# A change to a kernel

A Trainium2 kernel in raw Bass. Each change is traced through the code before it is run; then its result is given, and at the end why.

## The inputs

From the reference program:

~~~python
kernel_name = 'mk_flamingo_gated_d1_seqx_r2_ee2f4d'
~~~

The reference program's inputs, by name, type and shape:

~~~text
x: float32 [2, 2048, 512]
ctx_1024: float32 [2, 77, 512]
g_xattn: float32 [1]
g_ffn: float32 [1]
L0_xattn_Wq: float32 [512, 512]
L0_xattn_bq: float32 [512]
L0_xattn_Wk: float32 [512, 512]
L0_xattn_bk: float32 [512]
L0_xattn_Wv: float32 [512, 512]
L0_xattn_bv: float32 [512]
L0_xattn_Wo: float32 [512, 512]
L0_xattn_bo: float32 [512]
L0_ffn_w1: float32 [2048, 512]
L0_ffn_b1: float32 [2048]
L0_ffn_w2: float32 [512, 2048]
L0_ffn_b2: float32 [512]
~~~

## The kernel

This version passes the check below. Parts that the changes do not touch are left out, as marked.

~~~python
from contextlib import ExitStack
import concourse.bass as bass
from concourse import mybir
F32 = mybir.dt.float32
F32R = mybir.dt.float32r
BF16 = mybir.dt.bfloat16
INT8 = mybir.dt.int8
ALU = mybir.AluOpType
ACT = mybir.ActivationFunctionType
AX = mybir.AxisListType
P = 128
D = 512
KD = D // P
HEADS = 16
DK = D // HEADS
B = 2
S = 2048
NK = 77
F = 2048
MF = F // P
CH = 512
TT = CH // P
NT = B * S // P
NC = B * S // CH
PAIRS = HEADS // 2
GROUPS = HEADS // 4
# ... lines 27 to 32 left out
MAGIC = 1.5 * 2.0**23
# ... lines 34 to 37 left out
def idle_turns(nc, sh, bank, n):
    for _ in range(n):
        nc.tensor.transpose(sh.ps[:, bank, 0:P], sh.ident[:], sh.ident[:])
def program(nc, x, x_t, ctx_t, wq_t, wk_t, wv_t, wo_t, bq, bk, bv, bo, w1_t, b1, w2_t, b2, g_xattn, g_ffn,
            eye, group_ones, out):
    with ExitStack() as whole:
        def keep(name, shape, dt=F32):
            return whole.enter_context(nc.sbuf_tensor(name, shape, dt))
        def sem(name):
            return whole.enter_context(nc.semaphore(name))
        sh = Shared()
        sh.x1 = keep("x1", [P, NT, D])
        sh.w1_i8 = keep("w1_i8", [P, KD, F], INT8)
        sh.ident = keep("ident", [P, P])
        sh.b1 = keep("b1_sb", [P, MF])
        sh.gate = keep("gate", [P, 2])
        sh.mean2 = keep("mean2", [P, NT])
        sh.rstd2 = keep("rstd2", [P, NT])
        sh.amax2 = keep("amax2", [P, NT])
        sh.sw1 = keep("sw1", [P, 1])
        sh.sw2 = keep("sw2", [P, 1])
        sh.x1_out = sem("x1_out")
        sh.h_in = [[sem(f"h_in{s}_{q}") for q in range(MF // MQ)] for s in range(2)]
        sh.h_in_kept = [[sem(f"h_in_kept{s}_{q}") for q in range(MF // MQ)] for s in range(2)]
        sh.x1_in = [sem(f"x1_in{s}") for s in range(2)]
        sh.ps = whole.enter_context(nc.psum_tensor("ps", [P, 8, 512], F32))
        sh.x1_dram = nc.dram_tensor("x1_dram", [NC, P, TT, D], F32, kind="Internal").ap()
        sh.h_dram = nc.dram_tensor("h_dram", [NC - KEPT, P, MF, CH], F32, kind="Internal").ap()
        with ExitStack() as early:
            sh.w1_q = early.enter_context(nc.sbuf_tensor("w1_q", [P, KD, F], BF16))
# ... lines 68 to 85 left out
        with ExitStack() as mlp:
            sh.h_q0 = mlp.enter_context(nc.sbuf_tensor("h_q0", [P, MF, CH], BF16))
            sh.w2_q = mlp.enter_context(nc.sbuf_tensor("w2_q", [P, MF, D], BF16))
            sh.h_sb = mlp.enter_context(nc.sbuf_tensor("h_sb", [P, 2, MF // MQ, MQ, CH], F32))
            sh.xo = mlp.enter_context(nc.sbuf_tensor("xo", [P, 2, TT, D], F32))
            sh.b2 = mlp.enter_context(nc.sbuf_tensor("b2_sb", [P, D], F32))
            sh.hmax = mlp.enter_context(nc.sbuf_tensor("hmax", [P, NC // 2 * MF + 1], F32))
            hidden(nc, sem, sh, w2_t, b2)
            output(nc, sem, sh, out)
def attention(nc, sem, sh, x, x_t, ctx_t, wq_t, wk_t, wv_t, wo_t, bq, bk, bv, bo, w1_t, b1, g_xattn, g_ffn,
              eye, group_ones):
    ps, x1, prob, v = sh.ps, sh.x1, sh.prob, sh.v
# ... lines 98 to 100 left out
    LAST = NC - 1
    with ExitStack() as own:
# ... lines 103 to 131 left out
        flat_x1 = x1[:, :, :].rearrange("p t d -> p (t d)")
        flat_c = c_sb[:, :, :].rearrange("p g n -> p (g n)")
        RAW_T = 2 * TT
        W1_T = NT - KD * F // D
        wq_raw = prob[:, 2:4, :].rearrange("p s n -> p (s n)").rearrange("p (k n) -> p k n", k=KD)
        wo_raw = sh.w1_i8[:, :, :].rearrange("p k f -> p (k f)").bitcast(F32).rearrange("p (k n) -> p k n", k=KD)
        wk_raw = x1[:, RAW_T:RAW_T + KD, :]
        wv_raw = x1[:, RAW_T + KD:RAW_T + 2 * KD, :]
# ... lines 140 to 144 left out
        W0, W1, BC, BS = 4, 5, 6, 7
# ... lines 146 to 206 left out
        rsum_on = sem("rsum_on")
# ... lines 208 to 213 left out
        x1_on = sem("x1_on")
# ... lines 215 to 222 left out
        normal_on = sem("normal_on")
        def batch(c):
            return c // (NC // B)
        def first_bank(t):
            return (W0, W1, BC, BS)[t]
# ... lines 228 to 235 left out
        def row_bank(n):
            return BS if n == 1 else BC
# ... lines 238 to 243 left out
        with nc.Block() as block:
            @block.sync
            def _(sp):
# ... lines 247 to 250 left out
                def load_x(c):
# ... lines 252 to 255 left out
                    sp.dma_start(x1[:, c * TT:(c + 1) * TT, :], x_v[c]).then_inc(x_in, 16)
                def load_xt(n, k):
                    if n == 1 and k < 2:
                        sp.wait_ge(xt_mm, TT)
                    elif k < 2:
# ... lines 261 to 264 left out
                def store_x1(c):
                    sp.wait_ge(x1_on, TT * c + TT)
                    if c:
                        sp.wait_ge(x1_out, 16 * c)
                    sp.dma_start(sh.x1_dram[c], x1[:, c * TT:(c + 1) * TT, :]).then_inc(x1_out, 16)
                sp.dma_start(sh.ident[:], eye).then_inc(ident_in, 16)
                for t in range(TT):
                    sp.dma_start(x1[:, t, :], x_v[0][:, t, :]).then_inc(x0_in[t], 16)
# ... lines 273 to 292 left out
                for i in range(1, NC):
                    n = i + 1
                    if n < NC:
# ... lines 296 to 301 left out
                    if i == 2:
                        for c in range(W1_T // TT + 1, NC):
# ... lines 304 to 310 left out
            def _(pe):
                def transposes(t):
                    pe.wait_ge(xn_on, t + 1)
                    for k in range(KD):
                        mm = nc.tensor.transpose(ps[:, first_bank(t), k * P:(k + 1) * P],
                                                 xr[:, t % 2, k * P:(k + 1) * P], sh.ident[:])
                    mm.then_inc(xt_mm, 1)
                def row_turn(n):
# ... lines 319 to 321 left out
                    for t in range(TT):
                        mm = nc.tensor.transpose(ps[:, row_bank(n), t * P:(t + 1) * P],
                                                 rstd1[:, t:t + 1].to_broadcast([P, P]), sh.ident[:])
                    mm.then_inc(row_mm, 1)
                def weight_means():
# ... lines 327 to 329 left out
                    for j, (w, k) in enumerate(terms):
                        mm = nc.tensor.matmul(ps[:, BC, :], sh.pick[:, GROUPS:GROUPS + 1].to_broadcast([P, P]),
                                              w[:, k, :], start=(j == 0), stop=(j == len(terms) - 1))
                    mm.then_inc(wmean_mm, 1)
                def project_q(c, m):
                    if m >= 2:
                        pe.wait_ge(q_lo_on, KD * c + m - 1)
                    elif c >= 2:
                        pe.wait_ge(x1_on, TT * (c - 2) + m + 1)
                    elif c == 1:
# ... lines 340 to 342 left out
                    for j, (w, r, k) in enumerate(terms):
# ... lines 344 to 350 left out
                        mm = nc.tensor.matmul(ps[:, W0 if m % 2 == 0 else W1, :], w[:, k, m * P:(m + 1) * P],
                                              r[:, k, :], start=(j == 0), stop=(j == len(terms) - 1))
                    mm.then_inc(q_mm, 1)
                def scores_by_token(c, m):
# ... lines 355 to 359 left out
                    for t in range(TT):
                        mm = nc.tensor.matmul(ps[:, t, 0:4 * NK], q_hi[:, m, t * P:(t + 1) * P],
                                              k_hi[:, 4 * m:4 * m + 4, :].rearrange("p h n -> p (h n)"),
                                              start=True, stop=True)
                    mm.then_inc(smax_mm, 1)
                def transpose_max(c):
# ... lines 366 to 368 left out
                    elif c < LAST:
# ... lines 370 to 372 left out
                    for t in range(TT):
                        mm = nc.tensor.transpose(ps[:, BC, t * P:(t + 1) * P], neg_max[:, t, :], sh.ident[:])
                    mm.then_inc(nmt_mm, 1)
                def scores_by_key(c, g):
# ... lines 377 to 388 left out
                    for r in range(4):
                        rows = slice(DK * r, DK * (r + 1))
                        mm = nc.tensor.matmul(ps[0:NK, r, :], sh.pick[rows, g:g + 1].to_broadcast([DK, NK]),
                                              neg_max_t[rows, :], start=False, stop=True)
                        if r % 2:
                            mm.then_inc(s_mm, 1)
                def values(c, g):
# ... lines 396 to 400 left out
                    for r in range(4):
                        h = 4 * g + r
                        mm = nc.tensor.matmul(ps[DK * r:DK * (r + 1), BC, :], v[:, batch(c), h * DK:(h + 1) * DK],
                                              prob[:, (h // 2) % SLOTS, (h % 2) * CH:(h % 2 + 1) * CH],
                                              start=True, stop=True)
                    mm.then_inc(av_mm, 1)
                def sums(c, g):
                    if g == 0:
                        pe.wait_ge(rsum_on, c)
                    for r in range(4):
                        h = 4 * g + r
                        mm = nc.tensor.matmul(ps[DK * r:DK * (r + 1), BS, :], sh.ones_g[:, g, :],
                                              prob[:, (h // 2) % SLOTS, (h % 2) * CH:(h % 2 + 1) * CH],
                                              start=(g == 0), stop=(g == GROUPS - 1))
                    mm.then_inc(sum_mm, 1)
                def project_out(c, t, begin, end):
# ... lines 417 to 419 left out
                    for j in range(begin, end):
# ... lines 421 to 425 left out
                        mm = nc.tensor.matmul(ps[:, bank, :], a[:, k, t * P:(t + 1) * P], w[:, k, :],
                                              start=(j == 0), stop=(j == len(terms) - 1))
                    if end == len(terms):
                        mm.then_inc(o_mm, 1)
                def project_v(b, ks):
                    pe.wait_ge(v_in, 48)
                    for k in ks:
                        mm = nc.tensor.matmul(ps[0:NK, BC + b, :], ctx_sb[:, k, b * NK:(b + 1) * NK],
                                              wv_raw[:, k, :], start=(k == 0), stop=(k == KD - 1))
                    if KD - 1 in ks:
                        mm.then_inc(v_mm, 1)
                def project_k(m):
                    pe.wait_ge(k_in, 64)
                    for k in range(KD):
                        mm = nc.tensor.matmul(ps[:, m, 0:B * NK], wk_raw[:, k, m * P:(m + 1) * P], ctx_sb[:, k, :],
                                              start=(k == 0), stop=(k == KD - 1))
                    mm.then_inc(k_mm, 1)
# ... lines 443 to 470 left out
                def step(i):
# ... lines 472 to 499 left out
                    else:
                        idle_turns(nc, sh, W1, 16)
                    scores_by_key(i, 1)
                    values(i, 0)
                    sums(i, 0)
                    if older:
                        pe.wait_ge(x1_on, TT * (i - 2) + 3)
                    project_out(i - 1, 0, 0, 3)
                    scores_by_key(i, 2)
                    values(i, 1)
                    sums(i, 1)
                    if i == 1:
                        pe.wait_ge(w1max_on, KD + 1)
                        nc.tensor.transpose(ps[:, W1, 0:P], wmax[:, 0:1].to_broadcast([P, P]),
                                            sh.ident[:]).then_inc(w1max_mm, 1)
                    project_out(i - 1, 0, 3, ALL)
                    scores_by_key(i, 3)
                    if i == 1:
                        pe.wait_ge(w1max_on, KD + 2)
                    if older:
                        pe.wait_ge(x1_on, TT * (i - 2) + 4)
                    project_out(i - 1, 1, 0, 6 if i == LAST else ALL)
                    values(i, 2)
                    sums(i, 2)
                def last_steps():
                    values(LAST, GROUPS - 1)
                    sums(LAST, GROUPS - 1)
                    project_out(LAST - 1, 1, 6, ALL)
                    pe.wait_ge(x1_on, TT * (LAST - 1) + 1)
                    project_out(LAST - 1, 2, 0, ALL)
                    pe.wait_ge(c_on, GROUPS * NC)
                    project_out(LAST - 1, 3, 0, ALL)
                    hi, lo = c_parts(LAST)
                    pe.wait_ge(exp_on, PAIRS * NC)
                    first_half = [(k, t) for k in range(KD // 2) for t in range(TT)]
                    second_half = [(k, t) for t in range(TT) for k in range(KD // 2, KD)]
                    for k, t in first_half + second_half:
                        if t == 0:
                            pe.wait_ge(c_lo_on, GROUPS * LAST + k + 1)
                        for a, w in ((hi, wo_hi), (hi, wo_lo), (lo, wo_hi)):
                            mm = nc.tensor.matmul(ps[:, t, :], a[:, k, t * P:(t + 1) * P], w[:, k, :],
                                                  start=(k == 0 and a is hi and w is wo_hi),
# ... lines 542 to 548 stand in the diff
                transposes(1)
                project_k(0)
                transposes(2)
                transposes(3)
                for m in range(1, GROUPS):
                    project_k(m)
                first_step()
                pe.wait_ge(w_lo_on, 2 * KD)
                for i in range(1, NC):
                    step(i)
                last_steps()
            @block.scalar
            def _(act):
                def split_k(b):
                    if b:
                        act.wait_ge(s_mm, PAIRS * (NC // B))
                        act.wait_ge(k_split, b)
                        act.wait_ge(k_kept, 1)
                        src = sh.k_t1[:, :, :]
                    else:
                        act.wait_ge(k_biased, GROUPS)
                        act.wait_ge(k_zeroed, 1)
                        src = k_t[:, :, 0:NK]
                    for r in range(4):
                        hi = k_hi[DK * r:DK * (r + 1), :, :].rearrange("p (g r) n -> p g r n", r=4)[:, :, r, :]
                        nc.scalar.copy(hi, src[DK * r:DK * (r + 1)]).then_inc(k_split_hi, 1)
                def first_high(t):
                    act.wait_ge(xt_mm, t + 1)
                    nc.scalar.copy(xt_hi[:, :, t * P:(t + 1) * P],
                                   ps[:, first_bank(t), :].rearrange("p (k n) -> p k n", k=KD)
                                   ).then_inc(xt_hi_on, 1)
                def row_copy(n):
                    act.wait_ge(row_mm, n)
                    if n >= 2:
                        act.wait_ge(q_scaled, scaled_count(n - 1, KD - 1))
                    nc.scalar.copy(row[:], ps[:, row_bank(n), :]).then_inc(row_on, 1)
                def xt_high(n, k):
                    act.wait_ge(q_mm, KD * n)
                    act.wait_ge(xr_in[k % 2], xr_value(n, k))
                    nc.scalar.copy(xt_hi[:, k, :], xr[:, k % 2, :]).then_inc(xt_hi_on, 1)
                def q_high(c, m):
# ... lines 590 to 593 left out
                    nc.scalar.activation(q_hi[:, m, :], ps[:, W0 if m % 2 == 0 else W1, :], ACT.Identity,
                                         bias=sh.bq[:, m:m + 1]).then_inc(q_hi_on, 1)
# ... lines 596 to 606 left out
                def c_copy(c, g):
# ... lines 608 to 610 left out
                    elif g == 2:
# ... lines 612 to 614 left out
                def c_high(c, g):
                    act.wait_ge(cn_on, GROUPS * c + g + 1)
                    if c == LAST:
                        act.wait_ge(q_mm, KD * NC)
                    elif c:
                        act.wait_ge(o_mm, TT * c)
                    nc.scalar.copy(c_parts(c)[0][:, g, :], c_sb[:, g, :]).then_inc(c_hi_on, 1)
                def centre2(c, t):
# ... lines 623 to 625 left out
                    nc.scalar.activation(cen[:], x1[:, n_, :], ACT.Identity, bias=mv2[:, t, 0:1],
                                         scale=-1.0).then_inc(ln2_cen, 1)
                def round_w1(k):
                    act.wait_ge(w1max_on, KD + 3)
                    nc.scalar.activation(w1_raw[:, k, :], w1_raw[:, k, :], ACT.Copy, bias=MAGIC,
                                         scale=wmax[:, 2:3]).then_inc(w1_rounded, 1)
                def first_step():
                    for m in range(KD):
# ... lines 634 to 640 left out
                        if m == 0:
                            act.wait_ge(wmean_mm, 1)
                            nc.scalar.activation(wq_mean[:], ps[:, BC, :], ACT.Copy,
                                                 scale=1.0 / D).then_inc(wmean_on, 1)
# ... lines 645 to 664 left out
                def step(i):
                    n = i + 1
                    older, nxt = i >= 2, n < NC
# ... lines 668 to 704 left out
                def last_steps():
# ... lines 706 to 711 left out
                    for t in range(TT):
                        act.wait_ge(ln2_aggr, TT * LAST + t + 1)
                        nc.scalar.activation(c_sb[:, t, :], x1[:, TT * LAST + t, :], ACT.Identity,
                                             bias=mv2[:, t, 0:1], scale=-1.0).then_inc(tail_cen, 1)
# ... lines 716 to 727 left out
                for i in range(1, NC):
# ... lines 729 to 731 left out
            def _(dve):
                def split_k(b):
                    if b:
                        dve.wait_ge(s_mm, PAIRS * (NC // B))
# ... lines 736 to 750 left out
                def stats1(c):
                    dve.wait_ge(x_in, 16 * c)
                    for t in range(TT):
                        nc.vector.bn_stats(st1[:, t, :], x1[:, c * TT + t, :]).then_inc(ln1_stats, 1)
# ... lines 755 to 758 left out
                def first_stats(t):
                    dve.wait_ge(x0_in[t], 16)
                    nc.vector.bn_stats(st1[:, t, :], x1[:, t, :]).then_inc(ln1_stats, 1)
# ... lines 762 to 764 left out
                def normalize1(t):
# ... lines 766 to 768 left out
                    nc.vector.tensor_scalar(xr[:, t % 2, :], x1[:, t, :], mv1[:, t, 0:1], rstd1[:, t:t + 1],
                                            ALU.subtract, ALU.mult).then_inc(xn_on, 1)
# ... lines 771 to 775 left out
                def q_scale(c, m):
# ... lines 777 to 779 left out
                    nc.vector.tensor_tensor(bank, bank, row[:], ALU.mult).then_inc(q_scaled, 1)
                def q_low(c, m):
                    dve.wait_ge(q_hi_on, KD * c + m + 1)
                    nc.vector.scalar_tensor_tensor(q_lo[:, m, :], ps[:, W0 if m % 2 == 0 else W1, :],
                                                   sh.bq[:, m:m + 1], q_hi[:, m, :].bitcast(F32), ALU.add,
                                                   ALU.subtract).then_inc(q_lo_on, 1)
                def add_bv(b):
                    dve.wait_ge(v_mm, b + 1)
                    nc.vector.tensor_tensor(v[0:NK, b, :], ps[0:NK, BC + b, :], bv_sb[0:NK, :], ALU.add
# ... lines 789 to 796 left out
                def divide(c, g):
                    dve.wait_ge(c_on, GROUPS * c + g + 1)
                    dve.wait_ge(rsum_on, c + 1)
# ... lines 800 to 802 left out
                    nc.vector.tensor_tensor(c_sb[:, g, :], c_sb[:, g, :], rsum_g[:], ALU.mult).then_inc(cn_on, 1)
                def reciprocals(c):
                    dve.wait_ge(sum_mm, GROUPS * c + GROUPS)
                    dve.wait_ge(cn_on, GROUPS * c)
                    nc.vector.reciprocal(rsum[:], ps[:, BS, :]).then_inc(rsum_on, 1)
                def residual(c, t):
# ... lines 809 to 811 left out
                    nc.vector.scalar_tensor_tensor(x1[:, n_, :], ps[:, out_bank(c, t), :], sh.gate[:, 0:1], x1[:, n_, :],
                                                   ALU.mult, ALU.add).then_inc(x1_on, 1)
                def stats2(c, t):
                    n_ = TT * c + t
                    dve.wait_ge(x1_on, n_ + 1)
                    nc.vector.bn_stats(st2[:, t, :], x1[:, n_, :]).then_inc(ln2_stats, 1)
# ... lines 818 to 826 left out
                def tail_stats(t):
                    n_ = TT * LAST + t
                    dve.wait_ge(x1_on, n_ + 1)
                    nc.vector.bn_stats(st1[:, t, :], x1[:, n_, :]).then_inc(ln2_stats, 1)
# ... lines 831 to 848 left out
                def w1_scale():
# ... lines 850 to 852 left out
                    nc.vector.tensor_scalar(sh.sw1[:], wmax[:, 1:2], MIN_RANGE, 1.0 / QP, ALU.max,
                                            ALU.mult).then_inc(sw1_on, 1)
                    dve.wait_ge(sw1_on, 1)
                    nc.vector.reciprocal(wmax[:, 2:3], sh.sw1[:]).then_inc(w1max_on, 1)
                def first_step():
# ... lines 858 to 877 left out
                    nc.vector.tensor_scalar(sh.bo_gate[:], sh.bo_gate[:], sh.gate[:, 0:1], None,
                                            ALU.mult).then_inc(bog_on, 1)
# ... lines 880 to 882 left out
                def step(i):
# ... lines 884 to 915 left out
                    if i + 2 < NC:
# ... lines 917 to 953 left out
                for r in range(4):
                    q = slice(DK * r, DK * (r + 1))
                    nc.vector.tensor_copy(sh.pick[q, 0:GROUPS], sh.ident[q, DK * r:DK * r + GROUPS]).then_inc(idents_on, 1)
# ... lines 957 to 973 left out
                for m in range(GROUPS):
                    dve.wait_ge(k_mm, m + 1)
                    nc.vector.tensor_scalar(k_t[:, m, :], ps[:, m, 0:B * NK], bk_sb[:, m:m + 1], float(DK) ** -0.5,
                                            ALU.add, ALU.mult).then_inc(k_biased, 1)
                split_k(0)
                first_step()
                for i in range(1, NC):
# ... lines 981 to 983 left out
            def _(pool):
                def rstd_1(c):
                    pool.wait_ge(ln1_aggr, TT * c + TT)
                    nc.gpsimd.tensor_scalar(ve1[:], mv1[:, :, 1], EPS, 1.0, ALU.add, ALU.mult).then_inc(ln1_ve, 1)
# ... lines 988 to 997 left out
                def rstd_2(c):
                    cols = slice(c * TT, (c + 1) * TT)
                    pool.wait_ge(ln2_aggr, TT * c + TT)
                    nc.gpsimd.tensor_tensor(ve2[:], mv2[:, :, 1], eps_t[:], ALU.add).then_inc(ln2_ve, 1)
# ... lines 1002 to 1004 left out
                def normalize2(c):
# ... lines 1006 to 1008 left out
                    nc.gpsimd.tensor_scalar(neg_mean[:], sh.mean2[:, cols], -1.0, 0.0, ALU.mult,
                                            ALU.add).then_inc(normal_on, 1)
                    pool.wait_ge(normal_on, (TT + 1) * c + 1)
                    pool.wait_ge(x1_out, 16 * (c + 1))
                    pool.wait_ge(ln2_amax, TT * (c + 1))
                    for t in range(TT):
                        xa = x1[:, TT * c + t, :]
                        nc.gpsimd.tensor_scalar(xa, xa, neg_mean[:, t:t + 1], sh.rstd2[:, TT * c + t:TT * c + t + 1],
                                                ALU.add, ALU.mult).then_inc(normal_on, 1)
# ... lines 1018 to 1022 left out
                def add_bias(c, t):
# ... lines 1024 to 1028 left out
                    xa = x1[:, c * TT + t, :]
                    nc.gpsimd.tensor_tensor(xa, xa, sh.bo_gate[:], ALU.add).then_inc(xg_on, 1)
# ... lines 1031 to 1053 left out
                def step(i):
                    n = i + 1
                    nxt = n < NC
                    if i == 2:
                        for k in range(KD):
# ... lines 1059 to 1061 left out
                            nc.gpsimd.tensor_scalar(sh.w1_i8[:, k, :], w1_raw[:, k, :], -MAGIC, 1.0, ALU.add,
                                                    ALU.mult).then_inc(w1_narrow, 1)
# ... lines 1064 to 1071 left out
                    else:
                        pool.wait_ge(q_mm, KD * NC)
# ... lines 1074 to 1085 left out
                    if n + 1 < NC:
# ... lines 1087 to 1099 left out
                for p in range(2):
                    t2 = slice(2 * p, 2 * p + 2)
                    pool.wait_ge(ln1_aggr, 2 * p + 2)
                    nc.gpsimd.tensor_scalar(ve1[:, t2], mv1[:, t2, 1], EPS, 1.0, ALU.add, ALU.mult).then_inc(ln1_ve, 1)
                    pool.wait_ge(ln1_ve, p + 1)
                    nc.gpsimd.tensor_tensor(rstd1[:, t2], ve1[:, t2], minus_half[:, t2], ALU.pow).then_inc(ln1_rstd, 1)
                first_step()
                for i in range(1, NC):
                    step(i)
                last_steps()
def hidden(nc, sem, sh, w2_t, b2):
    ps, x1, hmax, x1_out = sh.ps, sh.x1, sh.hmax, sh.x1_out
    NJ = NC // 2
    PT = 2 * TT
    RING = 4
    YS = 4
    Q_AT = (0, 2, 4, 6, 8, 10, 11, 12)
    T_AT = (2, 4, 6, 8, 10, 12, 13, 14)
    W2_AT = (1, 3, 5, 7, 9, 13, 14, 15)
    h_kept = x1[:, :, :].rearrange("p t d -> p (t d)").rearrange("p (m n) -> p m n", m=MF)
    with ExitStack() as own:
        def sb(name, shape, dt=F32):
            return own.enter_context(nc.sbuf_tensor(name, shape, dt))
        xq_t = sh.h_sb[:, 1].rearrange("p q m n -> p (q m n)").bitcast(BF16).rearrange(
            "p (c k n) -> p c k n", c=NC, k=KD)
        w1_q = sh.w1_q
        w2_raw = sh.h_sb[:, 0].rearrange("p q m n -> p (q m) n")
        h_ring = sh.xo[:, :, :, :].rearrange("p s t d -> p (s t d)").rearrange("p (r n) -> p r n", r=RING)
        ident_b = sb("ident_b", [P, P], BF16)
        y = sb("y", [P, YS, D])
        xq = sb("xq", [P, YS, D], BF16)
        w2m = sb("w2m", [P, MF])
        xmax = sb("xmax", [P, NT])
        sc = sb("sc", [P, 8])
        rs2 = sb("rs2", [P, NT])
        b1s = sb("b1s", [P, MF])
        w2_in = sem("w2_in")
        b2_in = sem("b2_in")
        xmax_on = sem("xmax_on")
        xmax_mm = sem("xmax_mm")
        xs_on = sem("xs_on")
        y_on = sem("y_on")
        xq_on = sem("xq_on")
# ... lines 1143 to 1150 stand in the diff
        h_out = [sem(f"h_out{s}") for s in range(RING)]
        w2max_on = sem("w2max_on")
# ... lines 1153 to 1170 stand in the diff
                sp.dma_start(w2_raw[:, :, :], w2_t.rearrange("(m p) d -> p m d", p=P)).then_inc(w2_in, 16)
                sp.dma_start(sh.b2[:], b2.rearrange("(o d) -> o d", o=1).to_broadcast([P, D])).then_inc(b2_in, 16)
                with sp.Fori(0, NJ - KEPT // 2) as j:
                    for m in range(MF):
                        sp.wait_ge(h_on, MF * j + m + 1)
                        apart(sp)
                        sp.dma_start(sh.h_dram[bass.ds(2 * j, 2), :, m, :].rearrange("s p n -> p s n"),
                                     h_ring[:, m % RING, :].rearrange("p (s n) -> p s n", s=2)
                                     ).then_inc(h_out[m % RING], 16)
                sp.wait_ge(x1_out, 16 * NC)
                sp.wait_ge(b2_in, 16)
                for s in range(RING):
                    sp.wait_ge(h_out[s], 16 * (NJ - KEPT // 2) * (MF // RING))
                sp.wait_ge(hmax_on, MF * (NJ - 1))
                for s in range(2):
                    sp.dma_start(sh.xo[:, s, :, :], sh.x1_dram[NC - KEPT + s]).then_inc(sh.x1_in[s], 16)
                sp.wait_ge(h_mm, MF * (NJ - 1))
                for q in range(NJ - 1):
                    sp.dma_start(sh.h_sb[:, 1, q, :, :], sh.h_dram[1][:, q * MQ:(q + 1) * MQ, :]
                                 ).then_inc(sh.h_in[1][q], 16)
                for q in range(MF // MQ):
                    sp.wait_ge(w2_done, q + 1)
                    sp.dma_start(sh.h_sb[:, 0, q, :, :], sh.h_dram[0][:, q * MQ:(q + 1) * MQ, :]
                                 ).then_inc(sh.h_in[0][q], 16)
            @block.tensor
# ... lines 1196 to 1201 stand in the diff
                    for k in range(KD):
# ... lines 1203 to 1221 stand in the diff
                    if s:
                        mm.then_inc(h_mm, 1)
                def step(j, first, last):
# ... lines 1225 to 1233 stand in the diff
                                     [(k, s) for k in range(KD) for s in range(2)]):
                            mm = nc.tensor.matmul(ps[:, 2 * (m % 2) + s, :], w1_q[:, k, m * P:(m + 1) * P],
                                                  xq_t[:, one(2 * j + s), k, :], start=(k == 0),
                                                  stop=(k == KD - 1))
                            if by_half and k == KD - 1 and s == 0:
                                mm.then_inc(h_mm, 1)
                        mm.then_inc(h_mm, 1)
                        if last and m == 1:
                            pe.wait_ge(w2max_on, MF + 1)
                            nc.tensor.transpose(ps[:, TW, 0:P], sc[:, 5:6].to_broadcast([P, P]),
# ... lines 1244 to 1263 stand in the diff
                        transposes(PT + T_AT.index(m), T_AT.index(m))
                step(0, True, False)
                with pe.Fori(1, NJ - 1) as j:
                    step(j, False, False)
                step(NJ - 1, False, True)
                idle_turns(nc, sh, TX, 16)
# ... lines 1270 to 1282 stand in the diff
                    is_first = isinstance(j, int) and j == 0
                    for m in range(MF):
                        act.wait_ge(h_mm, MF * j + m + 1)
                        bank = first_bank(m) if is_first else 2 * (m % 2)
# ... lines 1287 to 1293 stand in the diff
                            if not isinstance(j, int) or m >= RING:
                                act.wait_ge(hmax_on, MF * j + m + 1 - RING)
                        if last and m == MF - 1:
                            nc.scalar.activation(dst[:, 0:CH], ps[:, bank, :], ACT.Gelu,
                                                 bias=b1s[:, m:m + 1], scale=sc[:, 4:5]).then_inc(h_on, 1)
                            act.wait_ge(h_mm, MF * j + m + 2)
                            nc.scalar.activation(dst[:, CH:2 * CH], ps[:, bank + 1, :], ACT.Gelu,
                                                 bias=b1s[:, m:m + 1], scale=sc[:, 4:5]).then_inc(h_on, 1)
                            continue
                        nc.scalar.activation(dst.rearrange("p (s n) -> p s n", s=2),
                                             ps[:, bank:bank + 2, :], ACT.Gelu,
# ... lines 1305 to 1313 stand in the diff
                    step(j, False)
                step(NJ - 1, True)
            @block.vector
            def _(dve):
                nc.vector.tensor_tensor(xmax[:], sh.amax2[:], sh.rstd2[:], ALU.mult).then_inc(xmax_on, 1)
                dve.wait_ge(xmax_on, 1)
                nc.vector.tensor_reduce(sc[:, 0:1], xmax[:], AX.X, ALU.max).then_inc(xmax_on, 1)
                dve.wait_ge(xmax_mm, 1)
                nc.vector.tensor_reduce(sc[:, 1:2], ps[:, TX, 0:P], AX.X, ALU.max).then_inc(xmax_on, 1)
                dve.wait_ge(xmax_on, 3)
                nc.vector.tensor_scalar(sc[:, 2:3], sc[:, 1:2], MIN_RANGE, 1.0 / QP, ALU.max,
                                        ALU.mult).then_inc(xs_on, 1)
# ... lines 1326 to 1351 stand in the diff
                    xa = x1[:, i, :]
                    if not isinstance(n, int):
                        xa = xa.rearrange("p o d -> p (o d)")
                    col = slice(n, n + 1) if isinstance(n, int) else i
# ... lines 1356 to 1364 stand in the diff
                def step(j, last):
                    for m in range(MF):
                        if m in Q_AT and not last:
                            u = Q_AT.index(m)
                            normalized(PT * (j + 1) + u, u)
                            round_tile(PT * (j + 1) + u, u)
                        dve.wait_ge(h_on, MF * j + m + 1)
                        src = h_kept[:, m, :] if last else h_ring[:, m % RING, :]
                        n = MF * j + m
                        dst = hmax[:, n:n + 1] if isinstance(n, int) else hmax[:, bass.ds(n, 1)]
                        if last and m == MF - 1:
                            nc.vector.tensor_reduce(dst, src[:, 0:CH], AX.X, ALU.max,
                                                    apply_absolute_value=True).then_inc(hmax_on, 1)
                            dve.wait_ge(h_on, n + 2)
                            nc.vector.tensor_reduce(hmax[:, n + 1:n + 2], src[:, CH:2 * CH], AX.X, ALU.max,
                                                    apply_absolute_value=True).then_inc(hmax_on, 1)
                            continue
                        nc.vector.tensor_reduce(dst, src, AX.X, ALU.max, apply_absolute_value=True).then_inc(hmax_on, 1)
                        if last and m == 0:
                            dve.wait_ge(w2max_mm, 1)
                            nc.vector.tensor_reduce(sc[:, 6:7], ps[:, TW, 0:P], AX.X, ALU.max).then_inc(w2max_on, 1)
                            dve.wait_ge(w2max_on, MF + 2)
                            nc.vector.tensor_scalar(sh.sw2[:], sc[:, 6:7], MIN_RANGE, 1.0 / QP, ALU.max,
                                                    ALU.mult).then_inc(w2max_on, 1)
                            dve.wait_ge(w2max_on, MF + 3)
                            nc.vector.reciprocal(sc[:, 7:8], sh.sw2[:]).then_inc(w2max_on, 1)
                        if m in W2_AT and not last and not isinstance(j, int):
                            k = bass.ds((j - 1) * (MF // 2) + W2_AT.index(m), 1)
                            nc.vector.tensor_reduce(w2m[:, k], w2_raw[:, k, :], AX.X, ALU.max,
                                                    apply_absolute_value=True).then_inc(w2max_on, 1)
                step(0, False)
                dve.wait_ge(w2_in, 16)
                with dve.Fori(1, NJ - 1) as j:
                    step(j, False)
                dve.wait_ge(w2max_on, MF)
                nc.vector.tensor_reduce(sc[:, 5:6], w2m[:], AX.X, ALU.max).then_inc(w2max_on, 1)
                step(NJ - 1, True)
            @block.gpsimd
            def _(pool):
                nc.gpsimd.tensor_copy(ident_b[:], sh.ident[:]).then_inc(ident_b_on, 1)
                pool.wait_ge(w2max_on, MF + 4)
                for q in range(4):
                    w = w2_raw[:, 4 * q:4 * q + 4, :]
                    nc.gpsimd.tensor_scalar(w, w, sc[:, 7:8], MAGIC, ALU.mult, ALU.add).then_inc(w2_rounded, 1)
                    pool.wait_ge(w2_rounded, q + 1)
                    nc.gpsimd.tensor_scalar(sh.w2_q[:, 4 * q:4 * q + 4, :], w, -MAGIC, 1.0, ALU.add, ALU.mult
                                            ).then_inc(w2_done, 1)
def output(nc, sem, sh, out):
    ps, w2_q, h_sb, xo, x1_in = sh.ps, sh.w2_q, sh.h_sb, sh.xo, sh.x1_in
    out_v = out.rearrange("(c t p) d -> c p t d", p=P, t=TT)
    NJ = NC // 2
    NQ = MF // MQ
    h_kept = sh.x1[:, :, :].rearrange("p t d -> p (t d)").rearrange("p (m s n) -> p m s n", m=MF, s=2)
    with ExitStack() as own:
# ... lines 1419 to 1433 left out
        def at(a, j, s):
            return a[s + (2 * (j - 1) if j else NC - KEPT)]
# ... lines 1436 to 1441 left out
        with nc.Block() as block:
            @block.sync
            def _(sp):
                def load_h(j, s, qs=range(NQ)):
                    for q in qs:
                        if j == 2 and s == 0:
                            sp.wait_ge(hq_first, MQ * (q + 1))
                        elif j >= 2:
# ... lines 1450 to 1473 left out
                for t in range(TT):
                    sp.wait_ge(out_on, TT * (NC - 1) + t + 1)
# ... lines 1476 to 1479 left out
            def _(pe):
                def step(j, s):
                    u = 2 * j + s
                    for t in range(TT):
                        if not isinstance(j, int):
                            pe.wait_ge(out_on, TT * u + t - 7)
                        if isinstance(j, int) and t == TT - 1:
                            pe.wait_ge(hs_on, 2)
                        for m in range(MF):
                            if t == 0 and m % MQ == 0:
                                pe.wait_ge(hq_on, NQ * (u - 1) + m // MQ + 1)
                            mm = nc.tensor.matmul(ps[:, 4 * s + t, :], h_q[s][:, m, t * P:(t + 1) * P], w2_q[:, m, :],
                                                  start=(m == 0), stop=(m == MF - 1))
                        mm.then_inc(y_mm, 1)
                idle_turns(nc, sh, 6, 4)
                pe.wait_ge(hs_on, 1)
                nc.tensor.transpose(ps[:, 7, 0:P], hs[:, 0:1].to_broadcast([P, P]), sh.ident[:]).then_inc(hmax_mm, 1)
                idle_turns(nc, sh, 6, 14)
                for m in range(MF):
                    pe.wait_ge(hq_first, m + 1)
                    for t in range(TT):
                        mm = nc.tensor.matmul(ps[:, t, :], h_q[0][:, m, t * P:(t + 1) * P], w2_q[:, m, :],
                                              start=(m == 0), stop=(m == MF - 1))
                        if m == MF - 1:
                            mm.then_inc(y_mm, 1)
# ... lines 1505 to 1509 left out
            def _(act):
                for m in range(MF):
                    act.wait_ge(h_rnd_first, m + 1)
                    nc.scalar.activation(h_q[0][:, m, :], h_kept[:, m, 0, :], ACT.Copy,
                                         bias=-MAGIC).then_inc(hq_first, 1)
                for u in range(1, NC):
                    if u >= 2:
                        act.wait_ge(y_mm, TT * (u - 1))
                    for q in range(NQ):
                        act.wait_ge(h_rnd, NQ * (u - 1) + q + 1)
                        nc.scalar.activation(h_q[u % 2][:, q * MQ:(q + 1) * MQ, :], h_piece(u // 2, u % 2, q),
                                             ACT.Copy, bias=-MAGIC).then_inc(hq_on, 1)
            @block.vector
            def _(dve):
# ... lines 1524 to 1527 left out
                nc.vector.tensor_scalar(hs[:, 2:3], hs[:, 1:2], MIN_RANGE, 1.0 / QP, ALU.max,
                                        ALU.mult).then_inc(hs_on, 1)
# ... lines 1530 to 1532 left out
                def rounded(j, s):
                    for q in range(NQ):
                        src = h_piece(j, s, q)
                        if j:
                            dve.wait_ge(h_in(j, s, q), h_in_value(j))
                        nc.vector.tensor_scalar(src, src, hs[:, 3:4], MAGIC, ALU.mult, ALU.add).then_inc(h_rnd, 1)
                def results(j, s):
                    for t in range(TT):
# ... lines 1541 to 1543 left out
                        nc.vector.scalar_tensor_tensor(xo[:, s, t, :], ps[:, 4 * s + t, :], hs[:, 4:5],
                                                       xo[:, s, t, :], ALU.mult, ALU.add).then_inc(out_on, 1)
                for m in range(MF):
                    src = h_kept[:, m, 0, :]
                    nc.vector.tensor_scalar(src, src, hs[:, 3:4], MAGIC, ALU.mult, ALU.add).then_inc(h_rnd_first, 1)
                nc.vector.scalar_tensor_tensor(hs[:, 4:5], hs[:, 2:3], sh.sw2[:, 0:1], sh.gate[:, 1:2], ALU.mult,
                                               ALU.mult).then_inc(hs_on, 1)
                dve.wait_ge(hs_on, 5)
                nc.vector.tensor_scalar(b2s[:], sh.b2[:], hs[:, 4:5], None, ALU.mult).then_inc(hs_on, 1)
                rounded(0, 1)
                for u in range(NC):
                    if u < NC - 2:
                        rounded(u // 2 + 1, u % 2)
                    results(u // 2, u % 2)
            @block.gpsimd
            def _(pool):
                pool.wait_ge(hs_on, 6)
                with pool.Fori(0, NJ) as j:
                    for s in range(2):
                        pool.wait_ge(x1_in[s], 16 * j + 16)
                        for t in range(TT):
                            nc.gpsimd.tensor_tensor(xo[:, s, t, :], xo[:, s, t, :], b2s[:], ALU.add
# ... lines 1566 to 1596 left out
~~~

## The check

Each version is built for the chip and then run in the instruction-level simulator with its race detector on. The run must end, and the outputs must be finite and agree with the reference within bounds. A version can fail by a data race, a semaphore race, a deadlock, NaN or inf, wrong values, a read of memory that it has not written, or a refusal by the build. The simulator fills memory that was never written with NaN and refuses most reads of bytes that still belong to an earlier tile. The race detector takes semaphore waits and drains, with what follows from them, as order. Queue order serves between TensorE's matmuls and transposes, except in the row-tile case below; on another engine it does not order a compute instruction's write after an earlier compute instruction's read, whatever the distance. It also counts as data races, when nothing orders them, two engines on one PSUM bank and 32-partition quadrant, reads included; two matmuls from different row tiles of one tiling mode into one bank and quadrant; and two Pool instructions in which different Q7 cores both read or both write the same 16 partitions, the cores being counted from each operand's start partition. A wait on an engine's compute instruction covers its earlier compute instructions. Most reads of SBUF or PSUM bytes last written under another tensor's name are refused, padding included.

## Change 1, to the kernel above

~~~diff
--- before.py
+++ after.py
@@ -542,7 +542,15 @@
                                                   stop=(k == KD - 1 and a is lo))
                         if k == KD - 1:
                             mm.then_inc(o_mm, 1)
-                    idle_turns(nc, sh, BS, 36)
+                    pe.wait_ge(normal_on, 2 * (TT + 1))
+                    pe.wait_ge(x1_on, TT * LAST)
+                    pe.wait_ge(rsum_on, NC)
+                    for u in range(2 * TT - 1):
+                        if u >= TT:
+                            pe.wait_ge(x1_on, TT * LAST + u - TT + 1)
+                        for k in range(KD):
+                            nc.tensor.transpose(ps[:, (u + TT) % 8, k * P:(k + 1) * P], x1[:, u, k * P:(k + 1) * P],
+                                                sh.ident[:])
                 pe.wait_ge(ident_in, 16)
                 idle_turns(nc, sh, BS, 30)
                 transposes(0)
@@ -1143,8 +1151,10 @@
         xqt_mm = sem("xqt_mm")
         ident_b_on = sem("ident_b_on")
         xqt_on = sem("xqt_on")
-        words_act = sem("words_act")
-        words_dve = sem("words_dve")
+        turned_last = sem("turned_last")
+        scaled_act = sem("scaled_act")
+        scaled_dve = sem("scaled_dve")
+        words_on = sem("words_on")
         h_mm = sem("h_mm")
         h_on = sem("h_on")
         hmax_on = sem("hmax_on")
@@ -1153,18 +1163,19 @@
         w2max_mm = sem("w2max_mm")
         w2_rounded = sem("w2_rounded")
         w2_done = sem("w2_done")
-        T0, T1, TX, TW = 4, 5, 6, 7
+        T0, T1, TX, TW = 4, 5, 3, 7
         def one(j):
             return j if isinstance(j, int) else bass.ds(j, 1)
-        WORD_BANKS = (T0, T1, 1, 3, TW)
-        BY_DVE = (1, 3, 6)
-        def words_copied(u):
-            by_dve = sum(v <= u for v in BY_DVE)
-            return (words_dve, by_dve) if u in BY_DVE else (words_act, u + 1 - by_dve)
-        def words(u):
-            return ps[:, WORD_BANKS[u % len(WORD_BANKS)], :].rearrange("p (k n) -> p k n", k=KD)
+        BY_DVE = (2, 5)
+        ROUNDED = (0, 2, 1, 3, 4, 5, 6, 7)
+        def turned(u):
+            return ps[:, (u + TT) % 8, :]
+        def scaled_value(u):
+            return (scaled_dve, BY_DVE.index(u) + 1) if u in BY_DVE else (scaled_act, u + 1 - sum(v < u for v in BY_DVE))
+        def rounded_value(u):
+            return ROUNDED.index(u) + 1
         def first_bank(m):
-            return TX if m == 2 else 2 * (m % 2)
+            return (4, 6, 0)[m] if m < 3 else 2 * (m % 2)
         with nc.Block() as block:
             @block.sync
             def _(sp):
@@ -1196,6 +1207,9 @@
             def _(pe):
                 def transposes(n, u):
                     pe.wait_ge(xq_on, n - PT + 1)
+                    if isinstance(n, int) and n == PT:
+                        pe.wait_ge(ident_b_on, 1)
+                        pe.wait_ge(h_on, 1)
                     if not isinstance(n, int) or n >= PT + 2:
                         pe.wait_ge(xqt_on, n - PT - 1)
                     bank = ps[:, T0 if u % 2 == 0 else T1, 0:256].bitcast(BF16)
@@ -1203,19 +1217,10 @@
                         mm = nc.tensor.transpose(bank[:, k * P:(k + 1) * P], xq[:, u % YS, k * P:(k + 1) * P],
                                                  ident_b[:])
                     mm.then_inc(xqt_mm, 1)
-                def magic_words(u):
-                    pe.wait_ge(y_on, u + 1)
-                    if u >= len(WORD_BANKS):
-                        pe.wait_ge(*words_copied(u - len(WORD_BANKS)))
-                    for k in range(KD):
-                        mm = nc.tensor.transpose(ps[:, WORD_BANKS[u % len(WORD_BANKS)], k * P:(k + 1) * P],
-                                                 y[:, u % YS, k * P:(k + 1) * P], sh.ident[:])
-                    mm.then_inc(xqt_mm, 1)
                 def half(m, s):
-                    pe.wait_ge(words_act, (PT if s else TT) - sum(u < (PT if s else TT) for u in BY_DVE))
-                    pe.wait_ge(words_dve, sum(u < (PT if s else TT) for u in BY_DVE))
-                    if m == 2:
-                        pe.wait_ge(xmax_on, 3)
+                    pe.wait_ge(words_on, PT if s else TT)
+                    if m == 2 and s == 0:
+                        pe.wait_ge(*scaled_value(TT))
                     for k in range(KD):
                         mm = nc.tensor.matmul(ps[:, first_bank(m) + s, :], w1_q[:, k, m * P:(m + 1) * P],
                                               xq_t[:, s, k, :], start=(k == 0), stop=(k == KD - 1))
@@ -1225,9 +1230,7 @@
                     if not first:
                         pe.wait_ge(xqt_on, PT * j)
                     for m in range(3 if first else 0, MF):
-                        if first and m == 4:
-                            pe.wait_ge(h_on, 1)
-                        else:
+                        if not first or m > 3:
                             pe.wait_ge(h_on, MF * j + m - 1)
                         by_half = last and m == MF - 1
                         for k, s in ([(k, s) for s in range(2) for k in range(KD)] if by_half else
@@ -1244,20 +1247,18 @@
                                                 sh.ident[:]).then_inc(w2max_mm, 1)
                         if m in T_AT and not last:
                             transposes(PT * (j + 1) + T_AT.index(m), T_AT.index(m))
-                idle_turns(nc, sh, TW, 4)
-                pe.wait_ge(ident_b_on, 1)
+                idle_turns(nc, sh, TX, 4)
                 pe.wait_ge(xmax_on, 2)
                 nc.tensor.transpose(ps[:, TX, 0:P], sc[:, 0:1].to_broadcast([P, P]), sh.ident[:]).then_inc(xmax_mm, 1)
-                idle_turns(nc, sh, TW, 12)
-                for u in range(TT):
-                    magic_words(u)
-                half(0, 0)
-                magic_words(4)
-                magic_words(5)
-                half(1, 0)
-                magic_words(6)
-                magic_words(7)
-                half(2, 0)
+                pe.wait_ge(xmax_on, 3)
+                for k in range(KD):
+                    mm = nc.tensor.transpose(turned(PT - 1)[:, k * P:(k + 1) * P], x1[:, PT - 1, k * P:(k + 1) * P],
+                                             sh.ident[:])
+                mm.then_inc(turned_last, 1)
+                pe.wait_ge(*scaled_value(0))
+                idle_turns(nc, sh, T0, 8)
+                for m in range(3):
+                    half(m, 0)
                 for m in range(3):
                     half(m, 1)
                     if m in T_AT:
@@ -1270,13 +1271,10 @@
             @block.scalar
             def _(act):
                 def transposed(j, u):
-                    act.wait_ge(xqt_mm, PT * j + u + 1)
+                    act.wait_ge(xqt_mm, PT * (j - 1) + u + 1)
                     dst = xq_t[:, one(2 * j + u // TT), :, (u % TT) * P:(u % TT + 1) * P]
                     if not isinstance(j, int):
                         dst = dst.rearrange("p o k n -> p (o k) n")
-                    elif j == 0:
-                        nc.scalar.activation(dst, words(u), ACT.Copy, bias=-MAGIC).then_inc(words_act, 1)
-                        return
                     bank = ps[:, T0 if u % 2 == 0 else T1, 0:256].bitcast(BF16)
                     nc.scalar.copy(dst, bank.rearrange("p (k n) -> p k n", k=KD)).then_inc(xqt_on, 1)
                 def step(j, last):
@@ -1287,7 +1285,7 @@
                         if last:
                             dst = h_kept[:, m, :]
                             if m == 0:
-                                act.wait_ge(y_on, NT)
+                                act.wait_ge(y_on, NT - PT)
                         else:
                             dst = h_ring[:, m % RING, :]
                             act.wait_ge(h_out[m % RING], 16 * ((MF // RING) * j + m // RING))
@@ -1305,9 +1303,15 @@
                                              bias=b1s[:, m:m + 1], scale=sc[:, 4:5]).then_inc(h_on, 1)
                         if m in T_AT and not last:
                             transposed(j + 1, T_AT.index(m))
+                act.wait_ge(xs_on, 2)
                 for u in range(PT):
                     if u not in BY_DVE:
-                        transposed(0, u)
+                        if u >= YS:
+                            act.wait_ge(words_on, rounded_value(u - YS))
+                        if u == PT - 1:
+                            act.wait_ge(turned_last, 1)
+                        nc.scalar.activation(y[:, u % YS, :], turned(u), ACT.Copy, bias=MAGIC,
+                                             scale=sc[:, 3:4]).then_inc(scaled_act, 1)
                 act.wait_ge(xs_on, 5)
                 step(0, False)
                 with act.Fori(1, NJ - 1) as j:
@@ -1326,26 +1330,30 @@
                 dve.wait_ge(xs_on, 1)
                 nc.vector.reciprocal(sc[:, 3:4], sc[:, 2:3]).then_inc(xs_on, 1)
                 dve.wait_ge(xs_on, 2)
-                def copy_words(u):
-                    dve.wait_ge(xqt_mm, u + 1)
-                    nc.vector.tensor_scalar(xq_t[:, u // TT, :, (u % TT) * P:(u % TT + 1) * P], words(u), -MAGIC, 1.0,
-                                            ALU.add, ALU.mult).then_inc(words_dve, 1)
-                for u in range(PT):
+                def scaled(u):
                     if u >= YS:
-                        dve.wait_ge(xqt_mm, u - YS + 1)
-                    nc.vector.tensor_scalar(y[:, u % YS, :], x1[:, u, :], sc[:, 3:4], MAGIC, ALU.mult,
-                                            ALU.add).then_inc(y_on, 1)
-                    if u == TT - 1:
-                        copy_words(1)
-                        copy_words(3)
+                        dve.wait_ge(words_on, rounded_value(u - YS))
+                    nc.vector.tensor_scalar(y[:, u % YS, :], turned(u), sc[:, 3:4], MAGIC, ALU.mult,
+                                            ALU.add).then_inc(scaled_dve, 1)
+                def rounded(u):
+                    dve.wait_ge(*scaled_value(u))
+                    nc.vector.tensor_scalar(xq_t[:, u // TT, :, (u % TT) * P:(u % TT + 1) * P],
+                                            y[:, u % YS, :].rearrange("p (k n) -> p k n", k=KD), -MAGIC, 1.0,
+                                            ALU.add, ALU.mult).then_inc(words_on, 1)
+                scaled(2)
+                for u in (0, 2, 1, 3):
+                    rounded(u)
+                scaled(5)
+                for u in (4, 5, 6):
+                    rounded(u)
                 nc.vector.tensor_scalar(rs2[:], sh.rstd2[:], sc[:, 3:4], None, ALU.mult).then_inc(xs_on, 1)
                 nc.vector.tensor_tensor(sc[:, 4:5], sc[:, 2:3], sh.sw1[:], ALU.mult).then_inc(xs_on, 1)
                 dve.wait_ge(xs_on, 4)
                 nc.vector.tensor_scalar(b1s[:], sh.b1[:], sc[:, 4:5], None, ALU.mult).then_inc(xs_on, 1)
-                copy_words(6)
+                rounded(7)
                 def normalized(n, u):
                     if isinstance(n, int) and n < PT + YS:
-                        dve.wait_ge(xqt_mm, n - YS + 1)
+                        dve.wait_ge(words_on, PT)
                     else:
                         dve.wait_ge(xq_on, n - YS - PT + 1)
                     i = one(n)
@@ -1356,9 +1364,9 @@
                     nc.vector.tensor_scalar(y[:, u % YS, :], xa, sh.mean2[:, col], rs2[:, col], ALU.subtract,
                                             ALU.mult).then_inc(y_on, 1)
                 def round_tile(n, u):
-                    dve.wait_ge(y_on, n + 1)
+                    dve.wait_ge(y_on, n - PT + 1)
                     if not isinstance(n, int) or n >= PT + YS:
-                        dve.wait_ge(xqt_mm, n - YS + 1)
+                        dve.wait_ge(xqt_mm, n - YS - PT + 1)
                     apart(dve)
                     nc.vector.tensor_scalar(xq[:, u % YS, :], y[:, u % YS, :], MAGIC, -MAGIC, ALU.add,
                                             ALU.add).then_inc(xq_on, 1)
~~~

### Trace

1. Hunks in order.
- Attention tail: 36 idle turns in bank BS become three waits and fp32 transposes of x1 tiles 0..6 into banks (u+4)%8.
- Semaphores: `words_act` and `words_dve` go; `turned_last`, `scaled_act`, `scaled_dve` and `words_on` come.
- Constants: TX moves from 6 to 3; `first_bank` becomes (4, 6, 0), then 2*(m%2); `turned`, `scaled_value` and `rounded_value` are new.
- PE: `transposes` gains waits for n == PT, `magic_words` goes, `half` waits on `words_on`, the m == 4 wait merges, and the prologue is rewritten.
- ACT: the `xqt_mm` offset drops by PT, the `y_on` wait becomes NT-PT, and a scaling loop is added.
- DVE: `scaled` and `rounded` replace `copy_words`; the y and xq waits are re-based.

2. Tail transposes. Is x1[:, 0:8] final? `normalize2` gives one increment plus TT per chunk, so `normal_on` >= 10 covers chunks 0 and 1 by the printed lines (1018 to 1022 are left out). Tiles 16..31 hold w1 and tiles 8..15 wk/wv, so tiles 0..7 are not shared with those. Both operands are fp32 in SBUF and the output is fp32 in PSUM, so each transpose is legal.

3. Tail banks. u=0..3 write banks 4..7. `c_on` >= GROUPS*NC was awaited earlier for BC, `rsum_on` >= NC covers the reciprocal's read of BS, and `x1_on` >= 28 covers residuals through chunk LAST-1. u=4, 5, 6 write banks 0, 1, 2 after `x1_on` >= 29, 30, 31, that is after residual(LAST, 0..2) read those banks. All `o_mm` increments precede these waits in PE program order, so the residuals do not depend on them.

4. Hidden prologue. `idle_turns(nc, sh, TX, 4)` now writes bank 3 at once, and residual(LAST, 3) read bank 3 in the previous block. Is that ordered? The first DVE line of `hidden` reads `sh.rstd2`, written by Pool, without a wait, and the first DMA there fills reused memory the same way. The passing version therefore relies on the block's end joining the engines, and the bank 3 turn falls under that join.
Then `xmax_on` 2, the transpose of sc[:, 0:1] into bank 3, the DVE reduction raising `xmax_on` to 3, PE's wait for 3, and tile 7 into bank 3. The reduction's read is closed by `pe.wait_ge(xmax_on, 3)`.

5. Scaling counts. ACT order is u = 0, 1, 3, 4, 6, 7, giving `scaled_act` 1..6; the formula gives 1, 2, 3, 4, 5, 6. DVE takes u = 2, 5, giving `scaled_dve` 1, 2. ACT touches banks 4, 5, 7, 0, 2, 3 and DVE banks 6 and 1, so the two never share one.
y slots: u=4 waits `words_on` 1 (tile 0), u=5 waits 3 (tile 1), u=6 waits 2 (tile 2), u=7 waits 4 (tile 3). These match ROUNDED = 0, 2, 1, 3, and so on. u=7 also waits `turned_last`.
Is there a cycle? ACT u=7 needs only PE's early transpose and `words_on` 4; DVE's rounded(7) needs ACT's sixth increment. None.

6. Layout and arithmetic. `turned(u)` is 512 words as (k, token); `rounded` views y that way into xq_t's [P, KD, P] slice. ACT computes x*scale+MAGIC as one FMA, which the Trainium skill states for ACTIVATE's affine, so only near-tie rounding can differ from VectorE. `round_w1` already uses the same form, with a per-partition scale.

7. Halves. half(0,0) writes bank 4 after `scaled_act` 1 and `words_on` 4. half(1,0) writes bank 6, which scaled(2) read before rounded(2). half(2,0) writes bank 0 after `scaled_value(4)` = (`scaled_act`, 4). The s=1 halves write 5, 7, 1 after `words_on` 8. m=3 writes 2 and 3, whose tiles 6 and 7 are also covered by 8. m=4 waits `h_on` 3, so gelu m=2 has left banks 0 and 1; m=5 waits 4, which frees banks 2 and 3.

8. Pipeline counters. `transposes(8, 0)` writes bank 4 after `h_on` 1, when gelu m=0 has read banks 4 and 5. `xqt_mm` now starts at zero: ACT waits 1 for the first tile. DVE n=12 waits `xqt_mm` 1 and `xq_on` 1. `y_on` totals 24 = NT-PT. At n = 8..11, `words_on` 8 frees the y slots. All agree.

9. Other users of TX. The moved constant also appears on a line outside the hunks: after `step(NJ - 1, False, True)` stands `idle_turns(nc, sh, TX, 16)`. Previously that wrote bank 6; now it writes ps[:, 3, 0:128]. Who uses bank 3 at that point?
In the last step, m=15: 2*(15%2) = 2, so s=0 goes to bank 2 and s=1 to bank 3, with `by_half` true. PE's last wait for m=15 is `h_on` >= 48+14 = 62, which concerns m=13 and earlier. The s=1 matmuls end with `mm.then_inc(h_mm, 1)`, and the sixteen idle transposes follow on PE.

10. Is any wait between them? `idle_turns` contains only `nc.tensor.transpose`. ACT waits `h_mm` >= MF*j + m + 2 = 65, then reads `ps[:, bank + 1, :]` = bank 3, and increments `h_on`; PE never waits for that increment. TensorE queue order sets the transposes after the matmuls, but nothing orders them against the ACT read. The transposes write columns 0..127 of the bank that the gelu reads, in all four quadrants. The Trainium skill says that TensorE writing and ScalarE reading one bank and quadrant at once is a collision, and that the engines are ordered only by semaphores. The bytes overlap as well, so identity values could replace the first token tile of that hidden piece.

11. TW = 7 in the last step is untouched by this, since banks 6 and 7 were last used in the first step. T0 and T1 are not written in the last step.

12. The unordered pair in steps 9 and 10 is present on every schedule, whichever side runs first. Wrong values would be its consequence, while a detector that follows semaphore order should report the pair itself. No earlier fault was found. The forecast is a data race on PSUM bank 3 between the trailing idle transposes and the final gelu read.

Verdict before the run: it fails with a data race (chance of passing: 4 in 100).

### Result

The version failed with a data race.

~~~text
PsumBankConflict: PSUM bank conflict (core 0): Activation READ(ps) and the earlier PE WRITE(ps) both use PSUM bank 3, partitions 0-31, and nothing orders them: the earlier instruction is PE instruction #2489 and engine Activation is only synchronized with PE instructions through #2473.
Prior Instruction I-5294 :  PE Matmult out=[dt.float32@ps_set+1536:[[4096, 128], [1, 128]]] in=[dt.float32@ident_set:[[128, 128], [1, 128]], dt.float32@ident_set:[[128, 128], [1, 128]]] start_tensor_calc=True stop_tensor_calc=True is_transpose=True tile_size=(128, 128) tile_position=(0, 0) 
Current Instruction I-5638 : ACT Activation wait:S[h_mm]>=65 out=[dt.float32@x1_set+15872:[[16384, 128], [1, 512]]] in=[dt.float32@ps_set+1536:[[4096, 128], [1, 512]], dt.float32@b1s_set+15:[[16, 128], [1, 1]], dt.float32@sc_set+4:[[8, 128], [1, 1]], 0] func=ActivationFunctionType.Gelu  update:S[h_on]++1
~~~

## Trying a fix

Steps 9 and 10 found it. The PE write at `ps_set+1536` is bank 3, from `idle_turns(nc, sh, TX, 16)`; the ACT read is the last Gelu, at `h_mm` 65. PE #2489 lies beyond #2473. The trailing turns need the settled bank 6 they had before.

~~~diff
--- before.py
+++ after.py
@@ -1268,5 +1268,5 @@
                     step(j, False, False)
                 step(NJ - 1, False, True)
-                idle_turns(nc, sh, TX, 16)
+                idle_turns(nc, sh, 6, 16)
             @block.scalar
             def _(act):
~~~

Bank 6 was last read by the first step's Gelu for m=1, and PE has long since waited for a later `h_on`. The last step reads banks 0 to 3 and, through TW, bank 7, so the turns meet no open read. No count or space changes. What remains is a second fault in the later output block, or rounding near ties from the ScalarE scaling; both look unlikely. Chance of passing: 92 in 100.

The patched version passed the check.

The pass confirms that the sixteen trailing turns meet no unordered access in bank 6; the patched version was not run on a chip. The patch cures the fault: the turns leave the bank that the last gelu reads. It adds no wait and gives up nothing, since `TX` stays 3 for the prologue. Of the other uses of bank 3 in the prologue, the transpose of sc[:, 0:1] waits for `xmax_on` 2, the reduction waits for `xmax_mm` and tile 7 waits for `xmax_on` 3; the four turns that open the prologue have no wait of their own and rest on the join at the end of the attention block.

## Why change 1 failed

A TensorE write and a ScalarE read of one PSUM bank and quadrant need an order between them, and the PSUM page of the Trainium skill asks for a semaphore by bank and quadrant. Before the change `TX` = 6 protected the line without a wait, because no gelu in the last step reads bank 6.

The code leaves the pair unordered, so a chip would be exposed to the collision that step 10 describes (not run).

The trace in hindsight. The forecast before the run was right. Steps 9 and 10 decided it, and both hold when recounted: `TX` names bank 3 on an unchanged line, m = 15 uses banks 2 and 3, the last PE wait is `h_on` >= 62, and ACT waits for 65.

Step 4 rested on an inferred join at the end of the attention block, and step 2 on lines left out around `normal_on`. The patched version passes the check, so in the simulator the new tail transposes, the prologue's bank 3 turn and the re-based counters are ordered. No second fault showed.

To carry over. When a change gives a PSUM bank constant a new value, find every use of the name, unchanged lines included, and check at each which engine may still read or write the new bank with nothing to order it; filler transposes with no wait are writes too.
